# A change to a kernel

A Trainium2 kernel in raw Bass. Each change is traced through the code before it is run; then its result is given, and at the end why.

## The inputs

The reference program's inputs, by name, type and shape:

~~~text
x: float32 [16, 64, 512]
ctx_1024: float32 [16, 1601, 512]
L0_xattn_Wq: float32 [512, 512]
L0_xattn_bq: float32 [512]
L0_xattn_Wkv: float32 [512, 1024]
L0_xattn_bkv: float32 [1024]
L0_xattn_Wout: float32 [512, 512]
L0_xattn_bout: float32 [512]
L0_attn_Wq: float32 [512, 512]
L0_attn_Wk: float32 [512, 512]
L0_attn_Wv: float32 [512, 512]
L0_attn_Wo: float32 [512, 512]
L0_ffn_w1: float32 [8, 2048, 512]
L0_ffn_w2: float32 [8, 512, 1024]
L0_ffn_router_w: float32 [8, 512]
~~~

## The kernel

This version passes the check below. Parts that the changes do not touch are left out, as marked.

~~~python
from contextlib import ExitStack
import concourse.bass as bass
from concourse import mybir
F32 = mybir.dt.float32
F32R = mybir.dt.float32r
U32 = mybir.dt.uint32
I32 = mybir.dt.int32
ALU = mybir.AluOpType
ACT = mybir.ActivationFunctionType
AX = mybir.AxisListType
P = 128
B, LQ, D = 16, 64, 512
LC = 1601
H, HD = 16, 32
SCALE = HD ** -0.5
LN_EPS = 1e-5
LIN_EPS = 1e-6
NT = B * LQ
TT = NT // P
DT = D // P
# ... lines 21 to 23 left out
CW = 256
CHUNKS = 6
CHUNK_W = [CW] * (CHUNKS - 1) + [LC2 - CW * (CHUNKS - 1)]
# ... lines 27 to 30 left out
BANK = 512
BLOCK = 256
SLOTS = (2 * NT + E * (BLOCK - 1)) // BLOCK
# ... lines 34 to 51 left out
UNITS, AT = plan_units()
NU = len(UNITS)
LAST_OF_CHUNK = [max(n for n, u in enumerate(UNITS) if u[1] == c) for c in range(CHUNKS)]
# ... lines 55 to 59 left out
def build(nc, x, ctx, wq, bq, wk, wv, bk, bv, wout, bout, lwq, lwk, lwv, lwo, router, w1, w2, out):
    q_parts = nc.dram_tensor("q_parts", (2, D, NT), F32, kind="Internal").ap()
    attn_t = nc.dram_tensor("attn_t", (D, NT), F32, kind="Internal").ap()
    rows_in = nc.dram_tensor("rows_in", (SLOTS * BLOCK, D), F32, kind="Internal").ap()
    rows_out = nc.dram_tensor("rows_out", (SLOTS * BLOCK, D), F32, kind="Internal").ap()
    with ExitStack() as whole:
        ident = whole.enter_context(nc.sbuf_tensor("ident", [P, P], F32))
        cross_attention(nc, ident, x, ctx, wq, bq, wk, wv, bk, bv, q_parts, attn_t, rows_in, rows_out)
        x2 = whole.enter_context(nc.sbuf_tensor("x2", [P, TT, D], F32))
        weight = whole.enter_context(nc.sbuf_tensor("weight", [P, TT, 8], F32))
        place = whole.enter_context(nc.sbuf_tensor("place", [P, 2, TT], U32))
        slot_expert = whole.enter_context(nc.sbuf_tensor("slot_expert", [1, SLOTS + 1], I32))
        slot_pairs = whole.enter_context(nc.sbuf_tensor("slot_pairs", [1, 1], I32))
        linear_attention(nc, ident, x, attn_t, wout, bout, lwq, lwk, lwv, lwo, router,
                         x2, weight, place, slot_expert, slot_pairs, rows_in)
        experts(nc, ident, x2, weight, place, slot_expert, slot_pairs, rows_in, rows_out, w1, w2, out)
def cross_attention(nc, ident, x, ctx, wq, bq, wk, wv, bk, bv, q_parts, attn_t, rows_in, rows_out):
# ... lines 77 to 211 stand in the diff
        k_t = [sb(f"k_t{i}", [P, DT, LC2]) for i in range(2)]
        v = [sb(f"v{i}", [P, JT, D]) for i in range(2)]
# ... lines 214 to 220 stand in the diff
        row_sum = sb("row_sum", [P, 2])
        row_inv = sb("row_inv", [P, 2])
# ... lines 223 to 233 stand in the diff
        zeroed = sem("zeroed")
        q_loaded = [sem("q_loaded0"), sem("q_loaded1")]
        k_hi_done, k_lo_done, v_hi_done, v_lo_done = sem("k_hi_done"), sem("k_lo_done"), sem("v_hi_done"), sem("v_lo_done")
        scores_done, max_done, neg_done, exp_done = sem("scores_done"), sem("max_done"), sem("neg_done"), sem("exp_done")
# ... lines 238 to 242 left out
        pieces = SLOTS * BLOCK * D // piece // (B - 1)
        rows_flat = rows_in.rearrange("n d -> (n d)").rearrange("(k p c) -> k p c", p=P, c=RB * P // 2)
        SC = [(c * BANK, min(BANK, LC2 - c * BANK)) for c in range(4)]
        TG = [list(range(g * 4, min(g * 4 + 4, JT))) for g in range(4)]
# ... lines 247 to 252 stand in the diff
            with engine.Fori(0, (B - 2) // 2) as i:
                batch(i * 2 + 1, 1, True)
                batch(i * 2 + 2, 0, True)
            batch(B - 1, 1, False)
# ... lines 257 to 260 left out
        def splits_at(b, p, kv):
            found = []
            for c in range(CHUNKS):
# ... lines 264 to 270 left out
        def _(sp):
            def load_ctx(b, c):
                n = CHUNKS * b + c
                if positive(n - 1):
                    sp.wait_ge(ctx_lo_done, n - 1)
                w = DT * CHUNK_W[c]
                sp.dma_start(ctx_raw[c % 2][:, 0:w], ctx[b, :, bass.ds(DT * CW * c, w)] if isinstance(b, int)
                             else ctx[bass.ds(b, 1), :, DT * CW * c:DT * CW * c + w].rearrange("a p n -> p (a n)")
                             ).then_inc(ctx_loaded[c % 2], 16)
            def load_q(b, half):
                for part in range(2):
                    for e in range(2):
                        for copy in range(2):
# ... lines 284 to 286 left out
                            sp.dma_start(q_blocks[half][row:row + HD, :, part, LQ * e:LQ * e + LQ].bitcast(F32), src
                                         ).then_inc(q_loaded[half], 16)
            def batch(b, par, kv):
                if not kv:
                    tail = rows_out[(2 * PAIRS_MIN + 3) * BLOCK:, :].rearrange("(p r) d -> p (r d)", p=P)
                    w = zeros.shape[1]
                    sp.dma_start(tail.rearrange("p (r c) -> p r c", c=w),
                                 zeros[:].unsqueeze(1).to_broadcast([P, tail.shape[1] // w, w])).then_inc(tail_zeroed, 16)
                for p in range(PAIRS):
                    if p == 1 and positive(b):
                        sp.wait_ge(o_done, PAIRS * b)
                        sp.dma_start(attn_t.rearrange("(g p) n -> p g n", p=P)[:, :, bass.ds((b - 1) * LQ, LQ)],
                                     o_t[:]).then_inc(o_stored, 16)
                    if kv:
                        for k in range(pieces * p // PAIRS, pieces * (p + 1) // PAIRS):
                            sp.dma_start(rows_flat[bass.ds(b * pieces + k, 1)].rearrange("a p c -> (a p) c"), zeros[:]
                                         ).then_inc(rows_zeroed, 16)
                        for b_of, c in splits_at(b, p, kv):
                            load_ctx(b_of, c)
# ... lines 306 to 318 stand in the diff
            sp.wait_ge(o_stored, 16 * B)
            sp.wait_ge(rows_zeroed, 16 * pieces * (B - 1))
            sp.wait_ge(tail_zeroed, 16)
        @block.gpsimd
        def _(pool):
            def split_ctx(b, c, ks):
                n = CHUNKS * b + c
                w = DT * CHUNK_W[c]
                pool.wait_ge(ctx_hi_done, n + 1)
                if positive(ks):
                    pool.wait_ge(k_lo_done, ks)
                nc.gpsimd.tensor_tensor(ctx_lo[c % 2][:, 0:w], ctx_raw[c % 2][:, 0:w],
                                        ctx_hi[c % 2][:, 0:w].bitcast(F32), ALU.subtract).then_inc(ctx_lo_done, 1)
# ... lines 332 to 340 left out
            def batch(b, par, kv):
                chunks = CHUNKS * (b + 1) + (2 if isinstance(b, int) and b == 0 else 1)
                for p in range(PAIRS):
# ... lines 344 to 348 left out
                    nc.gpsimd.tensor_tensor(v_parts[:, :, 1, :], v[par][:, :, 64 * p:64 * p + 64],
                                            v_parts[:, :, 0, :].bitcast(F32), ALU.subtract).then_inc(v_lo_done, 1)
                    for b_of, c in splits_at(b, p, kv):
                        split_ctx(b_of, c, ks)
                        chunks = chunks + 1
# ... lines 354 to 359 stand in the diff
            for par in range(2):
                pool.wait_ge(zeroed, 3 + par)
                nc.gpsimd.memset(v[par][64:128, JT - 1, :], 0.0).then_inc(zeroed, 1)
            pool.wait_ge(zeroed, 5)
            for c in range(CHUNKS + 2):
                split_ctx(c // CHUNKS, c % CHUNKS, 0)
            for p in range(2):
                split_k(0, 0, p, CHUNKS + 2)
            over_batches(pool, batch)
        @block.vector
        def _(dve):
            def split_ctx(b, c):
                n = CHUNKS * b + c
                w = DT * CHUNK_W[c]
                dve.wait_ge(ctx_loaded[c % 2], (b * (CHUNKS // 2) + c // 2 + 1) * 16)
                if positive(n - 1):
                    before, at = (b, c - 2) if c >= 2 else (b - 1, c - 2 + CHUNKS)
                    dve.wait_ge(kv_done, NU * before + LAST_OF_CHUNK[at] + 1)
                nc.vector.tensor_copy(ctx_hi[c % 2][:, 0:w], ctx_raw[c % 2][:, 0:w]).then_inc(ctx_hi_done, 1)
            def split_k(b, par, p):
                s, g = p % 2, p // 2
                if p % 2 == 0:
                    dve.wait_ge(kv_copied, NU * b + K_WHOLE[p] + 1)
# ... lines 383 to 387 left out
            def outputs(n, p):
                s, g = p % 2, p // 2
                dve.wait_ge(pv_done, n + 1)
                for part in range(2):
                    nc.vector.tensor_reduce(o_sum[:, part, :], ps_o[64 * part:64 * part + 64, 0:2].rearrange("p h c -> p c h"),
                                            AX.X, ALU.add).then_inc(o_halves, 1)
                dve.wait_ge(o_halves, (n + 1) * 2)
                for e in range(2):
                    own = slice(HD * e, HD * e + HD)
                    ins = nc.vector.scalar_tensor_tensor(
                        out=o_t[64 * s + HD * e:64 * s + HD * e + HD, g, :], in0=o_sum[own, 0, LQ * e:LQ * e + LQ],
                        scalar=bv_sb[own, p:p + 1], in1=o_sum[own, 1, LQ * e:LQ * e + LQ], op0=ALU.add, op1=ALU.add)
                ins.then_inc(o_done, 1)
            def guard(n, p):
                q = p % 2
                dve.wait_ge(scores_done, n + 1)
                nc.vector.tensor_reduce(row_max[:, q:q + 1], ps_s[:, 0:LC], AX.X, ALU.max).then_inc(max_done, 1)
                dve.wait_ge(max_done, n + 1)
                nc.vector.tensor_scalar(neg_max[:, q:q + 1], row_max[:, q:q + 1], -SCALE, None, ALU.mult
                                        ).then_inc(neg_done, 1)
            def normalise(n, p):
                q = p % 2
# ... lines 410 to 416 stand in the diff
                dve.wait_ge(pt_hi_done, n * NG + g + 1)
                nc.vector.tensor_tensor(probs_t[0:m, j:j + k, 1, :], ps_turned[g][0:m, 0:k, :],
                                        probs_t[0:m, j:j + k, 0, :].bitcast(F32), ALU.subtract).then_inc(pt_lo_done, 1)
            def batch(b, par, kv):
                for p in range(PAIRS):
# ... lines 422 to 428 left out
                    for b_of, c in splits_at(b, p, kv):
                        split_ctx(b_of, c)
# ... lines 431 to 434 left out
                    rest(n, 3)
                    if two_on and p != PAIRS - 2:
                        split_k(*two_on)
                    if one_on:
# ... lines 439 to 446 stand in the diff
            split_k(0, 0, 1)
            normalise(0, 0)
            over_batches(dve, batch)
            outputs(PAIRS * B - 1, PAIRS - 1)
        @block.scalar
        def _(act):
            def copy_unit(b, par, n):
                kind, c, which = UNITS[n]
                bank = (NU * par + n) % 2
                act.wait_ge(kv_done, NU * b + n + 1)
                if n == 0 and not (isinstance(b, int) and b < 2):
                    act.wait_ge(k_lo_done, PAIRS * (b - 1))
                    act.wait_ge(v_lo_done, PAIRS * (b - 1))
                if kind == "K":
                    w = CHUNK_W[c]
                    nc.scalar.activation(k_t[par][:, which, CW * c:CW * c + w], ps_kv[bank][:, 0:w], ACT.Identity,
                                         bias=bk_sb[:, which:which + 1]).then_inc(kv_copied, 1)
                else:
                    m = rows(which)
                    nc.scalar.copy(v[par][0:m, which, :], ps_kv[bank][0:m, :]).then_inc(kv_copied, 1)
            def copy_group(n, p, g):
# ... lines 468 to 470 left out
                    act.wait_ge(pv_done, n)
                nc.scalar.copy(probs_t[0:m, j:j + k, 0, :], ps_turned[g][0:m, 0:k, :]).then_inc(pt_hi_done, 1)
            def exponent(n, p):
                q = p % 2
# ... lines 475 to 481 stand in the diff
                if p == 0:
                    act.wait_ge(kv_copied, NU * (b + 1))
                if positive(n):
                    act.wait_ge(pv_done, n)
                nc.scalar.copy(v_parts[:, :, 0, :], v[par][:, :, 64 * p:64 * p + 64]).then_inc(v_hi_done, 1)
            def batch(b, par, kv):
                for p in range(PAIRS):
                    n = PAIRS * b + p
                    for g in range(NG):
                        copy_group(n, p, g)
                        if g == 0:
                            round_v(b, par, p)
                        if g == NG - 1 and later(b, par, p, 1):
# ... lines 495 to 503 stand in the diff
        def _(pe):
            def unit(b, par, n):
                kind, c, which = UNITS[n]
                bank = ps_kv[(NU * par + n) % 2]
                if n == 0 or UNITS[n - 1][1] != c:
                    pe.wait_ge(ctx_lo_done, CHUNKS * b + c + 1)
                total = NU * b + n
# ... lines 511 to 513 left out
                for k in range(DT):
                    hi = ctx_hi[c % 2][:, k * w:(k + 1) * w]
                    lo = ctx_lo[c % 2][:, k * w:(k + 1) * w]
# ... lines 517 to 530 left out
            def scores(b, p):
                n = PAIRS * b + p
                half = p // 4
                pe.wait_ge(k_lo_done, n + 1)
                if p % 4 == 0:
                    pe.wait_ge(q_loaded[half], 128 * (b + 1))
# ... lines 537 to 553 left out
            def turn(n, q, g):
# ... lines 555 to 565 left out
            def batch(b, par, kv):
                for p in range(PAIRS):
                    n = PAIRS * b + p
                    one_on = later(b, par, p, 1)
                    def beside(gap):
                        for u in AT[p][gap] if kv else ():
                            unit(b + 1, 1 - par, u)
                    turn(n, p % 2, 0)
                    beside(0)
                    turn(n, p % 2, 1)
                    beside(1)
                    turn(n, p % 2, 2)
                    if one_on:
                        scores(one_on[0], one_on[2])
                    turn(n, p % 2, 3)
# ... lines 581 to 588 stand in the diff
                     x2, weight, place, slot_expert, slot_pairs, rows_in):
    with ExitStack() as mem:
        def sb(name, shape, dt=F32):
            return mem.enter_context(nc.sbuf_tensor(name, shape, dt))
        def sem(name):
            return mem.enter_context(nc.semaphore(name))
        xs = sb("xs2", [P, TT, D])
        o_t = sb("o_t2", [P, DT, NT])
        xn = sb("xn2", [P, TT, D])
        xn_t = sb("xn_t2", [P, DT, NT])
# ... lines 599 to 601 left out
        stats = sb("stats2", [P, TT, 6])
        mean_var = sb("mean_var2", [P, TT, 2])
        std = sb("std2", [P, TT])
        rstd = sb("rstd2", [P, TT])
        q_t = sb("lq_t", [P, DT, NT])
# ... lines 607 to 625 left out
        before = sb("before", [P, P])
# ... lines 627 to 642 left out
        def norm_rows(eng, t, source_ready, source, sems):
            stats_done, aggr_done, var_done, std_done, rstd_done, xn_done = sems
            if t < TT:
                source_ready(t)
                nc.vector.bn_stats(stats[:, t, :], source[:, t, :]).then_inc(stats_done, 1)
                eng.wait_ge(stats_done, t + 1)
                nc.vector.bn_aggr(mean_var[:, t, :], stats[:, t, :]).then_inc(aggr_done, 1)
                eng.wait_ge(aggr_done, t + 1)
                nc.vector.tensor_scalar(std[:, t:t + 1], mean_var[:, t, 1:2], LN_EPS, None, ALU.add).then_inc(var_done, 1)
            if t >= 1:
                r = t - 1
                eng.wait_ge(std_done, r + 1)
                nc.vector.reciprocal(rstd[:, r:r + 1], std[:, r:r + 1]).then_inc(rstd_done, 1)
                eng.wait_ge(rstd_done, r + 1)
                nc.vector.tensor_scalar(xn[:, r, :], source[:, r, :], mean_var[:, r, 0:1], rstd[:, r:r + 1],
                                        ALU.subtract, ALU.mult).then_inc(xn_done, 1)
        with ExitStack() as stage:
            def sem(name):
                return stage.enter_context(nc.semaphore("c1_" + name))
            o_loaded = [sem(f"o_loaded{i}") for i in range(4)]
            x_loaded = [sem(f"x_loaded{i}") for i in range(4)]
            bias_loaded = sem("bias_loaded")
# ... lines 665 to 667 left out
            norm_sems = [sem(n) for n in ("stats", "aggr", "var", "std", "rstd", "xn")]
            turned, xnt_done = sem("turned"), sem("xnt_done")
            block = stage.enter_context(nc.Block())
            @block.sync
            def _(sp):
                sp.dma_start(w_sb["wout"][:], wout.rearrange("(t p) n -> p t n", p=P)).then_inc(w_loaded["wout"], 16)
                for i in range(4):
                    part = slice(i * NT // 4, (i + 1) * NT // 4)
                    sp.dma_start(o_t[:, :, part], attn_t.rearrange("(g p) n -> p g n", p=P)[:, :, part]
                                 ).then_inc(o_loaded[i], 16)
                    if i == 0:
                        sp.dma_start(bout_sb[:], bout).then_inc(bias_loaded, 16)
                    sp.dma_start(xs[:, 2 * i:2 * i + 2, :], x.rearrange("(t p) d -> p t d", p=P)[:, 2 * i:2 * i + 2, :]
                                 ).then_inc(x_loaded[i], 16)
                for name, w in (("lwq", lwq), ("lwk", lwk), ("lwv", lwv), ("lwo", lwo)):
                    sp.dma_start(w_sb[name][:], w.rearrange("(t p) n -> p t n", p=P)).then_inc(w_loaded[name], 16)
                sp.dma_start(router_sb[:], router.rearrange("p (t e) -> p t e", t=DT)).then_inc(router_loaded, 16)
                for name in ("lwq", "lwk", "lwv", "lwo"):
                    sp.wait_ge(w_loaded[name], 16)
                sp.wait_ge(router_loaded, 16)
            @block.scalar
            def _(act):
                for t in range(TT + 1):
                    if t < TT:
                        act.wait_ge(norm_sems[2], t + 1)
                        nc.scalar.activation(std[:, t:t + 1], std[:, t:t + 1], ACT.Sqrt).then_inc(norm_sems[3], 1)
                    if t >= 1:
                        act.wait_ge(turned, t)
                        nc.scalar.copy(xn_t[:, :, (t - 1) * P:t * P],
                                       ps[2 + (t - 1) % 2][:].rearrange("p (k c) -> p k c", k=DT)).then_inc(xnt_done, 1)
            @block.vector
            def _(dve):
                def add_bias(t):
                    dve.wait_ge(x_loaded[t // 2], 16)
                    nc.vector.tensor_tensor(xs[:, t, :], xs[:, t, :], bout_sb[:], ALU.add).then_inc(x_biased, 1)
                def ready(t):
                    if t + 2 < TT:
                        add_bias(t + 2)
                    dve.wait_ge(proj_done, t + 1)
                    dve.wait_ge(x_biased, t + 1)
                    nc.vector.tensor_tensor(x2[:, t, :], ps[t % 2][:], xs[:, t, :], ALU.add).then_inc(x_added, 1)
                    dve.wait_ge(x_added, t + 1)
                dve.wait_ge(bias_loaded, 16)
                for t in range(2):
                    add_bias(t)
                for t in range(TT + 1):
                    norm_rows(dve, t, ready, x2, norm_sems)
            @block.tensor
            def _(pe):
                pe.wait_ge(w_loaded["wout"], 16)
                for t in range(TT + 2):
# ... lines 719 to 726 left out
                    if t >= 2:
                        r = t - 2
                        pe.wait_ge(norm_sems[5], r + 1)
                        if r >= 2:
                            pe.wait_ge(xnt_done, r - 1)
# ... lines 732 to 734 left out
                        last.then_inc(turned, 1)
        with ExitStack() as stage:
            def sem(name):
                return stage.enter_context(nc.semaphore("c2_" + name))
# ... lines 739 to 744 left out
            norm_sems = [sem(n) for n in ("stats", "aggr", "var", "std", "rstd", "xn")]
            turned, xnt_done = sem("turned"), sem("xnt_done")
            block = stage.enter_context(nc.Block())
# ... lines 748 to 758 left out
            def _(pe):
                for n in range(NF):
                    if n >= 4:
                        pe.wait_ge(mapped, n - 3)
                    for k in range(DT):
                        if n < TT:
                            g, half = n // 2, n % 2
# ... lines 766 to 771 left out
                for t in range(TT + TURN):
# ... lines 773 to 809 left out
                    if 0 <= r < TT:
                        pe.wait_ge(att_done, r + 1)
                        if r - (TURN - ATT_T) >= 1:
                            pe.wait_ge(xnt_done, r - (TURN - ATT_T))
# ... lines 814 to 829 left out
                    if 0 <= r < TT:
                        pe.wait_ge(norm_sems[5], r + 1)
                        pe.wait_ge(att_copied, min(TT, r + 1 + TURN - ATT_T))
                        if r >= 1:
                            pe.wait_ge(xnt_done, r)
# ... lines 835 to 837 left out
                        last.then_inc(turned, 1)
            @block.vector
            def _(dve):
                for i in range(2):
                    nc.vector.memset(v_two[i][:], 0.0).then_inc(zero_done, 1)
                for buf in (same_head, head_of, ones_two):
                    nc.vector.memset(buf[:], 0.0).then_inc(zero_done, 1)
# ... lines 845 to 851 left out
                for n in range(NF + 1):
# ... lines 853 to 857 left out
                    if n >= 1:
                        r = n - 1
                        dve.wait_ge(expo_done, r + 1)
                        nc.vector.scalar_tensor_tensor(out=mapped_to(r), in0=ps_map[r % 4], scalar=0.0,
                                                       in1=expo[r % 2][:], op0=ALU.max, op1=ALU.add).then_inc(mapped, 1)
# ... lines 863 to 901 left out
            def _(act):
# ... lines 903 to 934 left out
            def _(pool):
                nc.gpsimd.iota(lane[:], pattern=[[1, E]], base=0, channel_multiplier=0,
                               allow_small_or_imprecise_dtypes=True)
        with ExitStack() as stage:
            def sem(name):
                return stage.enter_context(nc.semaphore("c3_" + name))
# ... lines 941 to 945 left out
            block = stage.enter_context(nc.Block())
            @block.tensor
            def _(pe):
                for t in range(TT):
                    for k in range(DT):
                        last = nc.tensor.matmul(ps[2][:, t * E:(t + 1) * E], xn_t[:, k, t * P:(t + 1) * P],
                                                router_sb[:, k, :], start=(k == 0), stop=(k == DT - 1))
                last.then_inc(gated, 1)
                pe.wait_ge(consts, 3)
                pe.wait_ge(chosen_done, 1)
                picks = chosen[:].rearrange("p t e -> p (t e)")
                nc.tensor.matmul(ps[0][:, 0:TT * E], before[:], picks, start=True, stop=True)
                nc.tensor.matmul(ps[1][:, 0:TT * E], all_ones[:], picks, start=True, stop=True).then_inc(ranked, 1)
            @block.vector
            def _(dve):
# ... lines 961 to 1018 left out
            def _(pool):
                nc.gpsimd.memset(all_ones[:], 1.0).then_inc(consts, 1)
                nc.gpsimd.iota(slot[:], pattern=[[1, SLOTS + 1]], base=0, channel_multiplier=0,
                               allow_small_or_imprecise_dtypes=True).then_inc(consts, 1)
                pool.wait_ge(consts, 2)
                nc.gpsimd.affine_select(out=before[:], in_=all_ones[:], compare_op=ALU.is_gt, fill=0.0, base=0,
                                        pattern=[[1, P]], channel_multiplier=-1).then_inc(consts, 1)
                pool.wait_ge(placed, 1)
                for t in range(TT):
                    for k in range(2):
                        nc.gpsimd.indirect_dma_start(
                            out=rows_in, out_offset=bass.IndirectOffsetOnAxis(ap=place[:, k, t:t + 1], axis=0),
                            in_=xn[:, t, :], in_offset=None).then_inc(dispatched, 16)
                pool.wait_ge(dispatched, 16 * 2 * TT)
            @block.scalar
            def _(act):
                act.wait_ge(gneg_done, 1)
                for t in range(TT):
                    nc.scalar.activation(logits[:, t, :], ps[2][:, t * E:(t + 1) * E], ACT.Exp, bias=small[:, 1, t:t + 1],
                                         accum_out=small[:, 2, t:t + 1]).then_inc(gexp_done, 1)
def experts(nc, ident, x2, weight, place, slot_expert, slot_pairs, rows_in, rows_out, w1, w2, out):
    with ExitStack() as mem:
        def sb(name, shape, dt=F32):
            return mem.enter_context(nc.sbuf_tensor(name, shape, dt))
        def sem(name):
            return mem.enter_context(nc.semaphore("e_" + name))
        RAW = 4
# ... lines 1046 to 1077 left out
        block = mem.enter_context(nc.Block())
# ... lines 1079 to 1089 left out
        def _(sp):
# ... lines 1091 to 1116 left out
        def _(pool):
            def slot(s, par, turn, last):
                for c in range(NW2):
                    pool.wait_ge(w2_hi_done, NW2 * s + c + 1)
                    nc.gpsimd.tensor_tensor(w2_lo[par][:, WC * c:WC * c + WC, :], w2_raw[c % 2][:],
                                            w2_hi[par][:, WC * c:WC * c + WC, :].bitcast(F32), ALU.subtract
                                            ).then_inc(w2_lo_done, 1)
            end = over_slots(pool, slot)
            for r in range(RB):
                pool.wait_ge(down_stored[r], 16 * (end + 1))
            nc.gpsimd.tensor_tensor(stored_mark[:], ident[:, 0:1], ident[:, 1:2], ALU.subtract).then_inc(all_stored, 1)
            pool.wait_ge(all_stored, 1)
            for t in range(TT):
                for k in range(2):
                    n = 2 * t + k
                    if n >= TAKEN:
                        pool.wait_ge(weighed, n - TAKEN + 1)
                    nc.gpsimd.indirect_dma_start(
                        out=taken[n % TAKEN][:], out_offset=None, in_=rows_out,
                        in_offset=bass.IndirectOffsetOnAxis(ap=place[:, k, t:t + 1], axis=0)).then_inc(taken_done[n % TAKEN], 16)
        @block.scalar
        def _(act):
# ... lines 1139 to 1198 left out
        def _(dve):
# ... lines 1200 to 1242 left out
        def _(pe):
# ... lines 1244 to 1251 left out
            def up(s, par, u):
# ... lines 1253 to 1258 left out
                for side in range(2):
                    for k in range(DT):
                        hi, lo = w1_hi[u % RAW][:, k, side, :], w1_lo[u % RAW][:, k, side, :]
# ... lines 1262 to 1292 left out
def kernel(x, ctx_1024, L0_xattn_Wq, L0_xattn_bq, L0_xattn_Wkv, L0_xattn_bkv, L0_xattn_Wout, L0_xattn_bout,
# ... lines 1294 to 1299 left out
    ctx = np.zeros((B + 1, DT, P, LC2), np.float32)
    ctx[:B, :, :, :LC] = np.asarray(ctx_1024).transpose(0, 2, 1).reshape(B, DT, P, LC)
    ctx = np.concatenate([ctx[:, :, :, c * CW:c * CW + CHUNK_W[c]].transpose(0, 2, 1, 3).reshape(B + 1, P, -1)
# ... lines 1303 to 1321 left out
    args.append(nc.dram_tensor(_OUT, (NT, D), F32, kind="ExternalOutput").ap())
# ... lines 1323 to 1326 left out
~~~

## The check

Each version is built for the chip and then run in the instruction-level simulator with its race detector on. The run must end, and the outputs must be finite and agree with the reference within bounds. A version can fail by a data race, a semaphore race, a deadlock, NaN or inf, wrong values, a read of memory that it has not written, or a refusal by the build. The simulator fills memory that was never written with NaN and refuses most reads of bytes that still belong to an earlier tile.

## Change 1, to the kernel above

~~~diff
--- before.py
+++ after.py
@@ -77,135 +77,19 @@
     with ExitStack() as mem:
         def sb(name, shape, dt=F32):
             return mem.enter_context(nc.sbuf_tensor(name, shape, dt))
+        def sem(name):
+            return mem.enter_context(nc.semaphore(name))
         wk_hi = sb("wk_hi", [P, DT, D], F32R)
         wk_lo = sb("wk_lo", [P, DT, D], F32R)
         wv_hi = sb("wv_hi", [P, DT, D], F32R)
         wv_lo = sb("wv_lo", [P, DT, D], F32R)
+        bq_sb = sb("bq_sb", [P, DT])
         bk_sb = sb("bk_sb", [P, DT])
         bv_sb = sb("bv_sb", [2 * HD, PAIRS])
-        queries(nc, ident, x, wq, bq, wk, wv, bk, bv, wk_hi, wk_lo, wv_hi, wv_lo, bk_sb, bv_sb, q_parts)
-        attend(nc, ident, ctx, wk_hi, wk_lo, wv_hi, wv_lo, bk_sb, bv_sb, q_parts, attn_t, rows_in, rows_out)
-def queries(nc, ident, x, wq, bq, wk, wv, bk, bv, wk_hi, wk_lo, wv_hi, wv_lo, bk_sb, bv_sb, q_parts):
-    with ExitStack() as mem:
-        def sb(name, shape, dt=F32):
-            return mem.enter_context(nc.sbuf_tensor(name, shape, dt))
-        def sem(name):
-            return mem.enter_context(nc.semaphore(name))
-        xs = sb("xs", [P, TT, D])
-        xn = sb("xn", [P, TT, D])
-        xn_t = sb("xn_t", [P, DT, NT])
-        wq_sb = sb("wq_sb", [P, DT, D])
-        wk_raw = sb("wk_raw", [P, DT, D])
-        wv_raw = sb("wv_raw", [P, DT, D])
-        bq_sb = sb("bq_sb", [P, DT])
         stats = sb("stats", [P, TT, 6])
         mean_var = sb("mean_var", [P, TT, 2])
         std = sb("std", [P, TT])
         rstd = sb("rstd", [P, TT])
-        q_t = sb("q_t", [P, DT, NT])
-        q_hi = sb("q_hi", [P, DT, NT], F32R)
-        q_lo = sb("q_lo", [P, DT, NT], F32R)
-        ps_t = [mem.enter_context(nc.psum_tensor(f"ps_t{i}", [P, DT, P], F32)) for i in range(2)]
-        ps_q = [mem.enter_context(nc.psum_tensor(f"ps_q{i}", [P, BANK], F32)) for i in range(2)]
-        x_loaded = [sem(f"x_loaded{i}") for i in range(4)]
-        wq_loaded, bias_loaded = sem("wq_loaded"), sem("bias_loaded")
-        wk_loaded, wv_loaded = sem("wk_loaded"), sem("wv_loaded")
-        ident_zero, ident_made = sem("ident_zero"), sem("ident_made")
-        stats_done, var_done, std_done, rstd_done = sem("stats_done"), sem("var_done"), sem("std_done"), sem("rstd_done")
-        xn_done, transposed, xnt_done = sem("xn_done"), sem("transposed"), sem("xnt_done")
-        q_done, q_copied, q_hi_done, q_lo_done = sem("q_done"), sem("q_copied"), sem("q_hi_done"), sem("q_lo_done")
-        w_hi_done, w_lo_done, q_stored = sem("w_hi_done"), sem("w_lo_done"), sem("q_stored")
-        block = mem.enter_context(nc.Block())
-        @block.sync
-        def _(sp):
-            xv = x.rearrange("(t p) d -> p t d", p=P)
-            for i in range(4):
-                sp.dma_start(xs[:, 2 * i:2 * i + 2, :], xv[:, 2 * i:2 * i + 2, :]).then_inc(x_loaded[i], 16)
-            sp.dma_start(wq_sb[:], wq.rearrange("(t p) n -> p t n", p=P)).then_inc(wq_loaded, 16)
-            sp.dma_start(bq_sb[:], bq).then_inc(bias_loaded, 16)
-            sp.dma_start(bk_sb[:], bk).then_inc(bias_loaded, 16)
-            sp.dma_start(bv_sb[:], bv).then_inc(bias_loaded, 16)
-            sp.dma_start(wk_raw[:], wk.rearrange("(t p) n -> p t n", p=P)).then_inc(wk_loaded, 16)
-            sp.dma_start(wv_raw[:], wv.rearrange("(t p) n -> p t n", p=P)).then_inc(wv_loaded, 16)
-            sp.wait_ge(q_hi_done, 1)
-            sp.dma_start(q_parts[0].rearrange("(g p) n -> p g n", p=P), q_hi[:].bitcast(F32)).then_inc(q_stored, 16)
-            sp.wait_ge(q_lo_done, 1)
-            sp.dma_start(q_parts[1].rearrange("(g p) n -> p g n", p=P), q_lo[:].bitcast(F32)).then_inc(q_stored, 16)
-            sp.wait_ge(q_stored, 32)
-        @block.gpsimd
-        def _(pool):
-            nc.gpsimd.memset(ident[:], 0.0).then_inc(ident_zero, 1)
-            pool.wait_ge(ident_zero, 1)
-            nc.gpsimd.affine_select(out=ident[:], in_=ident[:], compare_op=ALU.not_equal, fill=1.0, base=0,
-                                    pattern=[[-1, P]], channel_multiplier=1).then_inc(ident_made, 1)
-            pool.wait_ge(wk_loaded, 16)
-            pool.wait_ge(w_hi_done, 1)
-            nc.gpsimd.tensor_tensor(wk_lo[:], wk_raw[:], wk_hi[:].bitcast(F32), ALU.subtract).then_inc(w_lo_done, 1)
-            pool.wait_ge(wv_loaded, 16)
-            pool.wait_ge(w_hi_done, 2)
-            nc.gpsimd.tensor_tensor(wv_lo[:], wv_raw[:], wv_hi[:].bitcast(F32), ALU.subtract).then_inc(w_lo_done, 1)
-        @block.vector
-        def _(dve):
-            for t in range(TT):
-                dve.wait_ge(x_loaded[t // 2], 16)
-                nc.vector.bn_stats(stats[:, t, :], xs[:, t, :]).then_inc(stats_done, 1)
-                dve.wait_ge(stats_done, t + 1)
-                nc.vector.bn_aggr(mean_var[:, t, :], stats[:, t, :]).then_inc(var_done, 1)
-            dve.wait_ge(var_done, TT)
-            nc.vector.tensor_scalar(std[:], mean_var[:, :, 1], LN_EPS, None, ALU.add).then_inc(var_done, 1)
-            dve.wait_ge(std_done, 1)
-            nc.vector.reciprocal(rstd[:], std[:]).then_inc(rstd_done, 1)
-            dve.wait_ge(rstd_done, 1)
-            for t in range(TT):
-                nc.vector.tensor_scalar(xn[:, t, :], xs[:, t, :], mean_var[:, t, 0:1], rstd[:, t:t + 1],
-                                        ALU.subtract, ALU.mult).then_inc(xn_done, 1)
-            dve.wait_ge(wk_loaded, 16)
-            nc.vector.tensor_copy(wk_hi[:], wk_raw[:]).then_inc(w_hi_done, 1)
-            dve.wait_ge(wv_loaded, 16)
-            nc.vector.tensor_copy(wv_hi[:], wv_raw[:]).then_inc(w_hi_done, 1)
-            dve.wait_ge(q_copied, 2 * DT)
-            nc.vector.tensor_copy(q_hi[:], q_t[:]).then_inc(q_hi_done, 1)
-            dve.wait_ge(q_hi_done, 1)
-            nc.vector.tensor_tensor(q_lo[:], q_t[:], q_hi[:].bitcast(F32), ALU.subtract).then_inc(q_lo_done, 1)
-        @block.scalar
-        def _(act):
-            act.wait_ge(var_done, TT + 1)
-            nc.scalar.activation(std[:], std[:], ACT.Sqrt).then_inc(std_done, 1)
-            for t in range(TT):
-                act.wait_ge(transposed, t + 1)
-                nc.scalar.copy(xn_t[:, :, t * P:(t + 1) * P], ps_t[t % 2][:]).then_inc(xnt_done, 1)
-            act.wait_ge(bias_loaded, 48)
-            for n in range(2 * DT):
-                g, half = n // 2, n % 2
-                act.wait_ge(q_done, n + 1)
-                nc.scalar.activation(q_t[:, g, half * BANK:(half + 1) * BANK], ps_q[n % 2][:], ACT.Identity,
-                                     bias=bq_sb[:, g:g + 1]).then_inc(q_copied, 1)
-        @block.tensor
-        def _(pe):
-            pe.wait_ge(ident_made, 1)
-            for t in range(TT):
-                pe.wait_ge(xn_done, t + 1)
-                if t >= 2:
-                    pe.wait_ge(xnt_done, t - 1)
-                for k in range(DT):
-                    last = nc.tensor.transpose(ps_t[t % 2][:, k, :], xn[:, t, k * P:(k + 1) * P], ident[:])
-                last.then_inc(transposed, 1)
-            pe.wait_ge(xnt_done, TT)
-            pe.wait_ge(wq_loaded, 16)
-            for n in range(2 * DT):
-                g, half = n // 2, n % 2
-                if n >= 2:
-                    pe.wait_ge(q_copied, n - 1)
-                for k in range(DT):
-                    last = nc.tensor.matmul(ps_q[n % 2][:], wq_sb[:, k, g * P:(g + 1) * P],
-                                            xn_t[:, k, half * BANK:(half + 1) * BANK], start=(k == 0), stop=(k == DT - 1))
-                last.then_inc(q_done, 1)
-def attend(nc, ident, ctx, wk_hi, wk_lo, wv_hi, wv_lo, bk_sb, bv_sb, q_parts, attn_t, rows_in, rows_out):
-    with ExitStack() as mem:
-        def sb(name, shape, dt=F32):
-            return mem.enter_context(nc.sbuf_tensor(name, shape, dt))
-        def sem(name):
-            return mem.enter_context(nc.semaphore(name))
         ctx_raw = [sb(f"ctx_raw{i}", [P, DT * CHUNK_MAX]) for i in range(2)]
         ctx_hi = [sb(f"ctx_hi{i}", [P, DT * CHUNK_MAX], F32R) for i in range(2)]
         ctx_lo = [sb(f"ctx_lo{i}", [P, DT * CHUNK_MAX], F32R) for i in range(2)]
@@ -214,7 +98,8 @@
         k_parts = sb("k_parts", [P, LC2], F32R)
         v_parts = sb("v_parts", [P, JT, 2, 2 * HD], F32R)
         q_blocks = [sb(f"q_blocks{i}", [P, PAIRS // 2, 2, P], F32R) for i in range(2)]
-        probs = [sb(f"probs{i}", [P, LC]) for i in range(2)]
+        probs_both = sb("probs_both", [P, 2 * LC])
+        probs = [probs_both[:, i * LC:(i + 1) * LC] for i in range(2)]
         probs_t = sb("probs_t", [P, JT, 2, P], F32R)
         row_max = sb("row_max", [P, 2])
         neg_max = sb("neg_max", [P, 2])
@@ -223,11 +108,29 @@
         o_sum = sb("o_sum", [2 * HD, 2, P])
         o_t = sb("o_t", [P, DT, LQ])
         zeros = sb("zeros", [P, RB * P // 2])
+        k_room, v_room = k_t[1][:].rearrange("p g n -> p (g n)"), v[1][:].rearrange("p t n -> p (t n)")
+        q_room = probs_t[:].rearrange("p t i n -> p (t i n)")
+        xs = k_room[:, 0:TT * D].rearrange("p (t d) -> p t d", t=TT)
+        wq_sb = k_room[:, TT * D:(TT + DT) * D].rearrange("p (t d) -> p t d", t=DT)
+        xn_t = v_room[:, 0:DT * NT].rearrange("p (t n) -> p t n", t=DT)
+        wk_raw = v_room[:, DT * NT:DT * (NT + D)].rearrange("p (t d) -> p t d", t=DT)
+        wv_raw = probs_both[:, 0:DT * D].rearrange("p (t d) -> p t d", t=DT)
+        q_hi = [q_room[:, i * BANK:(i + 1) * BANK] for i in range(2)]
+        q_lo = [q_room[:, (2 + i) * BANK:(3 + i) * BANK] for i in range(2)]
         ps_s = mem.enter_context(nc.psum_tensor("ps_s", [P, 4 * BANK], F32))
         ps_kv = [mem.enter_context(nc.psum_tensor(f"ps_kv{i}", [P, BANK], F32)) for i in range(2)]
         ps_pt = mem.enter_context(nc.psum_tensor("ps_pt", [P, 4, P], F32))
         ps_o = mem.enter_context(nc.psum_tensor("ps_o", [P, 4, P], F32))
         ps_turned = [ps_pt, ps_o, ps_pt, ps_pt]
+        x_loaded = [sem(f"x_loaded{i}") for i in range(4)]
+        wq_loaded, bias_loaded = sem("wq_loaded"), sem("bias_loaded")
+        wk_loaded, wv_loaded = sem("wk_loaded"), sem("wv_loaded")
+        ident_zero, ident_made = sem("ident_zero"), sem("ident_made")
+        stats_done, var_done, std_done, rstd_done = sem("stats_done"), sem("var_done"), sem("std_done"), sem("rstd_done")
+        xn_done, turned, xnt_done = sem("xn_done"), sem("turned"), sem("xnt_done")
+        q_done, q_hi_done, q_lo_done = sem("q_done"), sem("q_hi_done"), sem("q_lo_done")
+        q_stored = [[sem(f"q_{part}_stored{i}") for i in range(2)] for part in ("hi", "lo")]
+        w_hi_done, w_lo_done = sem("w_hi_done"), sem("w_lo_done")
         ctx_loaded = [sem("ctx_loaded0"), sem("ctx_loaded1")]
         ctx_hi_done, ctx_lo_done = sem("ctx_hi_done"), sem("ctx_lo_done")
         kv_done, kv_copied = sem("kv_done"), sem("kv_copied")
@@ -247,6 +150,15 @@
         NG = len(TG)
         def rows(j):
             return TAIL if j == JT - 1 else P
+        TURN_FROM, QUERY_FROM = 8, 16
+        NQ = 2 * DT
+        def start_steps():
+            for u in range(NU):
+                yield "unit", u
+                if TURN_FROM <= u < TURN_FROM + TT:
+                    yield "turn", u - TURN_FROM
+                if QUERY_FROM <= u < QUERY_FROM + NQ:
+                    yield "query", u - QUERY_FROM
         block = mem.enter_context(nc.Block())
         def over_batches(engine, batch):
             batch(0, 0, True)
@@ -306,13 +218,34 @@
                         if p in (4, PAIRS - 1):
                             sp.wait_ge(scores_done, PAIRS * b + (PAIRS // 2 if p == 4 else PAIRS))
                             load_q(b + 1, 0 if p == 4 else 1)
-            for c in range(2):
+            sp.dma_start(wk_raw, wk.rearrange("(t p) n -> p t n", p=P)).then_inc(wk_loaded, 16)
+            load_ctx(0, 0)
+            sp.dma_start(bk_sb[:], bk).then_inc(bias_loaded, 16)
+            sp.dma_start(bv_sb[:], bv).then_inc(bias_loaded, 16)
+            sp.dma_start(bq_sb[:], bq).then_inc(bias_loaded, 16)
+            sp.dma_start(wv_raw, wv.rearrange("(t p) n -> p t n", p=P)).then_inc(wv_loaded, 16)
+            xv = x.rearrange("(t p) d -> p t d", p=P)
+            for i in range(4):
+                sp.dma_start(xs[:, 2 * i:2 * i + 2, :], xv[:, 2 * i:2 * i + 2, :]).then_inc(x_loaded[i], 16)
+            load_ctx(0, 1)
+            sp.dma_start(wq_sb, wq.rearrange("(t p) n -> p t n", p=P)).then_inc(wq_loaded, 16)
+            for c in range(2, CHUNKS):
                 load_ctx(0, c)
+            for n in range(NQ):
+                g, half = n // 2, n % 2
+                if n == NQ // 2:
+                    load_ctx(1, 0)
+                for part, (done, buf) in enumerate(((q_hi_done, q_hi), (q_lo_done, q_lo))):
+                    sp.wait_ge(done, n + 1)
+                    sp.dma_start(q_parts[part, g * P:(g + 1) * P, half * BANK:(half + 1) * BANK],
+                                 buf[n % 2].bitcast(F32)).then_inc(q_stored[part][n % 2], 16)
+            for part in range(2):
+                for i in range(2):
+                    sp.wait_ge(q_stored[part][i], NQ // 2 * 16)
             sp.wait_ge(zeroed, 5)
             load_q(0, 0)
             load_q(0, 1)
-            for c in range(2, CHUNKS + 2):
-                load_ctx(c // CHUNKS, c % CHUNKS)
+            load_ctx(1, 1)
             over_batches(sp, batch)
             sp.wait_ge(o_done, PAIRS * B)
             sp.dma_start(attn_t.rearrange("(g p) n -> p g n", p=P)[:, :, (B - 1) * LQ:], o_t[:]).then_inc(o_stored, 16)
@@ -354,6 +287,10 @@
                     if two_on:
                         pool.wait_ge(v_lo_done, n + 1)
                         split_k(*two_on, chunks)
+            nc.gpsimd.memset(ident[:], 0.0).then_inc(ident_zero, 1)
+            pool.wait_ge(ident_zero, 1)
+            nc.gpsimd.affine_select(out=ident[:], in_=ident[:], compare_op=ALU.not_equal, fill=1.0, base=0,
+                                    pattern=[[-1, P]], channel_multiplier=1).then_inc(ident_made, 1)
             nc.gpsimd.memset(zeros[:], 0.0).then_inc(zeroed, 1)
             for half in range(2):
                 nc.gpsimd.memset(q_blocks[half][:].bitcast(F32), 0.0).then_inc(zeroed, 1)
@@ -410,7 +347,7 @@
                 dve.wait_ge(exp_done, n + 1)
                 nc.vector.reciprocal(row_inv[:, q:q + 1], row_sum[:, q:q + 1]).then_inc(inv_done, 1)
                 dve.wait_ge(inv_done, n + 1)
-                nc.vector.tensor_scalar(probs[q][:], probs[q][:], row_inv[:, q:q + 1], None, ALU.mult
+                nc.vector.tensor_scalar(probs[q], probs[q], row_inv[:, q:q + 1], None, ALU.mult
                                         ).then_inc(probs_done, 1)
             def rest(n, g):
                 m, k, j = rows(TG[g][0]), len(TG[g]), TG[g][0]
@@ -439,8 +376,45 @@
                         normalise(n + 1, one_on[2])
                     if two_on and p == PAIRS - 2:
                         split_k(*two_on)
-            for c in range(CHUNKS + 2):
-                split_ctx(c // CHUNKS, c % CHUNKS)
+            def rest_of_weights(i, raw, hi, lo):
+                dve.wait_ge(w_hi_done, i + 1)
+                nc.vector.tensor_tensor(lo[:], raw, hi[:].bitcast(F32), ALU.subtract).then_inc(w_lo_done, 1)
+            def norm_x():
+                for t in range(TT):
+                    dve.wait_ge(x_loaded[t // 2], 16)
+                    nc.vector.bn_stats(stats[:, t, :], xs[:, t, :]).then_inc(stats_done, 1)
+                    dve.wait_ge(stats_done, t + 1)
+                    nc.vector.bn_aggr(mean_var[:, t, :], stats[:, t, :]).then_inc(var_done, 1)
+                dve.wait_ge(var_done, TT)
+                nc.vector.tensor_scalar(std[:], mean_var[:, :, 1], LN_EPS, None, ALU.add).then_inc(var_done, 1)
+                dve.wait_ge(std_done, 1)
+                nc.vector.reciprocal(rstd[:], std[:]).then_inc(rstd_done, 1)
+                dve.wait_ge(rstd_done, 1)
+                for t in range(TT):
+                    nc.vector.tensor_scalar(xs[:, t, :], xs[:, t, :], mean_var[:, t, 0:1], rstd[:, t:t + 1],
+                                            ALU.subtract, ALU.mult).then_inc(xn_done, 1)
+            def rest_of_query(n):
+                dve.wait_ge(q_hi_done, n + 1)
+                if n >= 2:
+                    dve.wait_ge(q_stored[1][n % 2], n // 2 * 16)
+                nc.vector.scalar_tensor_tensor(
+                    out=q_lo[n % 2], in0=ps_s[:, n % 4 * BANK:(n % 4 + 1) * BANK], scalar=bq_sb[:, n // 2:n // 2 + 1],
+                    in1=q_hi[n % 2].bitcast(F32), op0=ALU.add, op1=ALU.subtract).then_inc(q_lo_done, 1)
+            split_ctx(0, 0)
+            rest_of_weights(0, wk_raw, wk_hi, wk_lo)
+            rest_of_weights(1, wv_raw, wv_hi, wv_lo)
+            split_ctx(0, 1)
+            norm_x()
+            split_ctx(0, 2)
+            split_ctx(0, 3)
+            dve.wait_ge(bias_loaded, 48)
+            for n in range(NQ):
+                if QUERY_FROM + n == LAST_OF_CHUNK[2] + 1:
+                    split_ctx(0, 4)
+                rest_of_query(n)
+            split_ctx(0, 5)
+            for c in range(2):
+                split_ctx(1, c)
             dve.wait_ge(zeroed, 5)
             split_k(0, 0, 0)
             guard(0, 0)
@@ -475,7 +449,7 @@
                 act.wait_ge(neg_done, n + 1)
                 if positive(n - 1):
                     act.wait_ge(pt_done, (n - 1) * NG)
-                nc.scalar.activation(probs[q][:], ps_s[:, 0:LC], ACT.Exp, bias=neg_max[:, q:q + 1], scale=SCALE,
+                nc.scalar.activation(probs[q], ps_s[:, 0:LC], ACT.Exp, bias=neg_max[:, q:q + 1], scale=SCALE,
                                      accum_out=row_sum[:, q:q + 1]).then_inc(exp_done, 1)
             def round_v(b, par, p):
                 n = PAIRS * b + p
@@ -495,9 +469,27 @@
                             exponent(n + 1, (p + 1) % PAIRS)
                         for u in (AT[p][g] if g < 2 else AT[p][2] + AT[p][3] if g == NG - 1 else []) if kv else []:
                             copy_unit(b + 1, 1 - par, u)
+            for i, (loaded, raw, hi) in enumerate(((wk_loaded, wk_raw, wk_hi), (wv_loaded, wv_raw, wv_hi))):
+                act.wait_ge(loaded, 16)
+                nc.scalar.copy(hi[:], raw).then_inc(w_hi_done, 1)
             act.wait_ge(zeroed, 5)
-            for u in range(NU):
-                copy_unit(0, 0, u)
+            act.wait_ge(bias_loaded, 48)
+            for kind, k in start_steps():
+                if kind == "unit":
+                    copy_unit(0, 0, k)
+                    if k == TURN_FROM - 3:
+                        act.wait_ge(var_done, TT + 1)
+                        nc.scalar.activation(std[:], std[:], ACT.Sqrt).then_inc(std_done, 1)
+                elif kind == "turn":
+                    act.wait_ge(turned, k + 1)
+                    nc.scalar.copy(xn_t[:, :, k * P:(k + 1) * P], (ps_pt, ps_o)[k % 2][:]).then_inc(xnt_done, 1)
+                else:
+                    act.wait_ge(q_done, k + 1)
+                    if k >= 2:
+                        act.wait_ge(q_lo_done, k - 1)
+                        act.wait_ge(q_stored[0][k % 2], k // 2 * 16)
+                    nc.scalar.activation(q_hi[k % 2], ps_s[:, k % 4 * BANK:(k % 4 + 1) * BANK], ACT.Identity,
+                                         bias=bq_sb[:, k // 2:k // 2 + 1]).then_inc(q_hi_done, 1)
             exponent(0, 0)
             over_batches(act, batch)
         @block.tensor
@@ -581,8 +573,34 @@
                     beside(2)
                     values(n)
                     beside(3)
-            for u in range(NU):
-                unit(0, 0, u)
+            pe.wait_ge(ident_made, 1)
+            for kind, k in start_steps():
+                if kind == "unit":
+                    if k == 0:
+                        pe.wait_ge(w_lo_done, 1)
+                    elif UNITS[k][0] == "V" and UNITS[k][2] == 0:
+                        pe.wait_ge(w_lo_done, 2)
+                    unit(0, 0, k)
+                elif kind == "turn":
+                    pe.wait_ge(xn_done, k + 1)
+                    if k >= 2:
+                        pe.wait_ge(xnt_done, k - 1)
+                    for i in range(DT):
+                        last = nc.tensor.transpose((ps_pt, ps_o)[k % 2][:, i, :], xs[:, k, i * P:(i + 1) * P], ident[:])
+                    last.then_inc(turned, 1)
+                else:
+                    g, half = k // 2, k % 2
+                    if k == 0:
+                        pe.wait_ge(wq_loaded, 16)
+                        pe.wait_ge(xnt_done, TT)
+                    if k >= 4:
+                        pe.wait_ge(q_lo_done, k - 3)
+                    for i in range(DT):
+                        last = nc.tensor.matmul(ps_s[:, k % 4 * BANK:(k % 4 + 1) * BANK], wq_sb[:, i, g * P:(g + 1) * P],
+                                                xn_t[:, i, half * BANK:(half + 1) * BANK],
+                                                start=(i == 0), stop=(i == DT - 1))
+                    last.then_inc(q_done, 1)
+            pe.wait_ge(q_lo_done, NQ)
             scores(0, 0)
             over_batches(pe, batch)
 def linear_attention(nc, ident, x, attn_t, wout, bout, lwq, lwk, lwv, lwo, router,
~~~

### Trace

1. The hunks in order.
 - `queries` and `attend` merge: one stack, one Block. `bq_sb`, `stats`, `mean_var`, `std`, `rstd` join it.
 - `probs` becomes two slices of `probs_both`.
 - Views: `xs`, `wq_sb` on `k_t[1]`; `xn_t`, `wk_raw` on `v[1]`; `wv_raw` on `probs_both`; `q_hi`, `q_lo` on `probs_t`. New semaphores.
 - `start_steps` interleaves units, turns and queries.
 - sync: new load order, per-query stores, `load_ctx(1, 0)` inside the store loop.
 - gpsimd: `ident` made first.
 - vector: weight remainders, `norm_x`, `rest_of_query`, `split_ctx` calls spread out.
 - scalar: weight rounding, `Sqrt` after unit 5, turn copies, `q_hi`.
 - tensor: turns into `ps_pt`/`ps_o`, queries into `ps_s` banks `k % 4`.

2. Extents of the views. With 13 row tiles, `v[1]` has 6656 columns: `xn_t` 0 to 4096, `wk_raw` 4096 to 6144. Pool's memset of `v[par][64:128, JT - 1, :]` starts at 12*512 = 6144. They touch but do not overlap. `k_t[1]` has at least 4*1601 = 6404 columns, and the views end at 12*512 = 6144. `probs_both` has 3202 against 2048. `probs_t` has 3328 against 4*512 = 2048. All fit.

3. Space. The removed stage's large buffers are now views or gone. Growth is 16 + 192 + 64 + 32 + 32 = 336 bytes per partition. The full total depends on lines left out (`LC2`, unseen buffers), so no exact sum can be formed. PSUM stays at 4 + 2 + 1 + 1 = 8 banks.

4. Weights. ACT waits `loaded` 16, writes `hi[:]`, raises `w_hi_done`. DVE waits `w_hi_done` i + 1, writes `lo`, raises `w_lo_done`. PE waits 1 before unit 0 and 2 before the V unit with `which` 0. The order of UNITS is left out; K before V and tile 0 first is consistent with the waits. DVE's read of `raw` is ordered after the load through ACT's wait.

5. Norm and turns. Can `norm_x` stall the start? DVE has already done `split_ctx(0, 0)`, both remainders and `split_ctx(0, 1)`. It then waits `std_done`. ACT gives that after `copy_unit(0, 0, 5)`, with `var_done` at 9. The first six units need only `ctx_lo_done` 2 and the weights, and DVE's part of both is already done. No cycle. Turn 0 comes after unit 8 and waits `xn_done` 1; turn 2 waits `xnt_done` 1, which frees `ps_pt`; turn 7 waits 6. The in-place write of `xs` follows every `bn_stats`, since DVE has waited `stats_done` for each t and then `var_done`.

6. Context chunks. `split_ctx(0, 2)` waits `kv_done` 8 and `split_ctx(0, 3)` 12; PE reaches unit 11 with turns 0 to 3 done, needing only `norm_x`. Sync's loads for c = 2, 3, 4, 5 wait `ctx_lo_done` 1, 2, 3, 4. The last needs chunk 3's split, which needs `kv_done` 12 and no query store. No cycle with the store loop behind it.

7. The fourth chunk. With six units per chunk, `LAST_OF_CHUNK[2]` is 17, so the branch fires at n = 2. There `kv_done` 18 is needed. PE runs unit 16, query 0, unit 17, query 1. Unit 18 needs `ctx_lo_done` 4, already available. Does ACT hold unit 17? Its order is unit 16, query 0, unit 17, query 1, and the first two queries wait only `q_done`. Closed. At sync's n = 4, `load_ctx(1, 0)` waits `ctx_lo_done` 5, from the split that precedes `rest_of_query(2)`. Closed.

8. Last chunks. `split_ctx(0, 5)` after query 7 waits `kv_done` 26; units 24 and 25 follow query 7 on PE and need at most `ctx_lo_done` 5. Unit 30 then needs `ctx_lo_done` 6. `split_ctx(1, 0)` waits 30, `split_ctx(1, 1)` waits 37 and the load that follows both `load_q` calls. Those need `q_stored` and `zeroed` 5 only. Its own wait is `ctx_lo_done` 6. It terminates.

9. Query buffers. `q_hi[0]` is rewritten at k = 2 after `q_lo_done` 1 (DVE has read it) and `q_stored[0][0]` 16 (the store has read it). k = 7 waits 6 and 3*16 = 48. `q_lo` waits `q_stored[1]` the same way. Could two stores share a semaphore in flight? Store 2 is issued after `q_hi_done` 3, which required 16 on that semaphore, so at most one is in flight on each. The Trainium skill (DMA: Bandwidth & Descriptors) says two in-flight DMAs on one semaphore can satisfy a wait early; that does not arise. The three bias loads share `bias_loaded`, but both waits are for the total, 48.

10. `ps_s` banks. ACT reads bank k % 4, then DVE after `q_hi_done`, so their reads of one bank are ordered. PE rewrites at k = 4 after `q_lo_done` 1, at k = 7 after 4. `scores(0, 0)` follows `q_lo_done` 8. The PSUM page's bank collision rule is met. `scalar_tensor_tensor` takes one PSUM tensor, one SBUF tensor and a pointer scalar, all at partition 0: legal.

11. Who overwrites the views next? `copy_unit(1, 1, u)` writes `k_t[1]` and `v[1]` with no k/v-lo wait for b = 1, only `kv_done`. That PE unit follows PE's waits on `xn_done`, `wq_loaded`, `xnt_done` and `w_lo_done`, and its own transposes and query matmuls; the skill says matmuls complete in program order. So `xs`, `wq_sb`, `xn_t` and `wk_raw` are all finished.

12. `exponent(0, 0)` writes `probs[0]` over `wv_raw`. It waits `neg_done`, behind `scores_done`, behind PE's `w_lo_done` 2. `exponent(1)`, touching the rest, comes later. ACT's `copy_group` writes `probs_t` over `q_hi` and `q_lo`: it depends on the turn of `probs`, hence on `scores(0, 0)`, hence on `q_loaded` 128, issued only after sync waited all four `q_stored` at 64. The same chain orders the loads from `q_parts` behind their stores.

13. Lost with the removed Block: its closing barrier. `ident` is now covered by `ident_made` on PE, `bk_sb` and `bq_sb` by ACT's 48, `bq_sb` and `bv_sb` by DVE's 48. `probs[q]` without `[:]` is a slice already and can be sliced again by the unseen turn lines; a 4-byte start at 1601*4 is element aligned.

14. Weighing: no fault stands in the printed lines. The riskiest new access is ACT writing `k_t[1]`/`v[1]` for batch 1 over `xs` and `xn_t`; it is closed by `act.wait_ge(kv_done, NU * b + n + 1)` behind PE's in-order queries. Remaining doubt lies in the left-out unit order and the space total. The forecast is a pass.

Verdict before the run: it passes the check (chance of passing: 84 in 100).

### Result

The version passed the check.

## Why change 1 passed

A near version failed with a semaphore race:

~~~text
SemaphoreRace: Activation (I-2284) waits for semaphore $120 q_stored >= 32, which can be met by SP (I-73) (incremented it to 16), SP (I-75) (incremented it to 32) and also by SP (I-77) (incremented it to 48), SP (I-79) (incremented it to 64): on hardware the wait may pass after either.
~~~

From that version to this one:

~~~diff
--- before.py
+++ after.py
@@ -129,5 +129,6 @@
         stats_done, var_done, std_done, rstd_done = sem("stats_done"), sem("var_done"), sem("std_done"), sem("rstd_done")
         xn_done, turned, xnt_done = sem("xn_done"), sem("turned"), sem("xnt_done")
-        q_done, q_hi_done, q_lo_done, q_stored = sem("q_done"), sem("q_hi_done"), sem("q_lo_done"), sem("q_stored")
+        q_done, q_hi_done, q_lo_done = sem("q_done"), sem("q_hi_done"), sem("q_lo_done")
+        q_stored = [[sem(f"q_{part}_stored{i}") for i in range(2)] for part in ("hi", "lo")]
         w_hi_done, w_lo_done = sem("w_hi_done"), sem("w_lo_done")
         ctx_loaded = [sem("ctx_loaded0"), sem("ctx_loaded1")]
@@ -238,6 +239,8 @@
                     sp.wait_ge(done, n + 1)
                     sp.dma_start(q_parts[part, g * P:(g + 1) * P, half * BANK:(half + 1) * BANK],
-                                 buf[n % 2].bitcast(F32)).then_inc(q_stored, 16)
-            sp.wait_ge(q_stored, 2 * NQ * 16)
+                                 buf[n % 2].bitcast(F32)).then_inc(q_stored[part][n % 2], 16)
+            for part in range(2):
+                for i in range(2):
+                    sp.wait_ge(q_stored[part][i], NQ // 2 * 16)
             sp.wait_ge(zeroed, 5)
             load_q(0, 0)
@@ -394,5 +397,5 @@
                 dve.wait_ge(q_hi_done, n + 1)
                 if n >= 2:
-                    dve.wait_ge(q_stored, 2 * 16 * (n - 1))
+                    dve.wait_ge(q_stored[1][n % 2], n // 2 * 16)
                 nc.vector.scalar_tensor_tensor(
                     out=q_lo[n % 2], in0=ps_s[:, n % 4 * BANK:(n % 4 + 1) * BANK], scalar=bq_sb[:, n // 2:n // 2 + 1],
@@ -484,5 +487,6 @@
                     act.wait_ge(q_done, k + 1)
                     if k >= 2:
-                        act.wait_ge(q_stored, 2 * 16 * (k - 1))
+                        act.wait_ge(q_lo_done, k - 1)
+                        act.wait_ge(q_stored[0][k % 2], k // 2 * 16)
                     nc.scalar.activation(q_hi[k % 2], ps_s[:, k % 4 * BANK:(k % 4 + 1) * BANK], ACT.Identity,
                                          bias=bq_sb[:, k // 2:k // 2 + 1]).then_inc(q_hi_done, 1)
~~~

The weakest place is the reuse of the two-slot buffers `q_hi` and `q_lo` while SP is still storing them. In the near version all stores raised one `q_stored`. ACT, before rewriting `q_hi[0]` for query 2, waited for 32, meaning both stores of query 0. SP does not wait for those before issuing query 1's stores, so four stores could be in flight. The message lists them: I-73 and I-75 reach 32, and I-77 and I-79 go on to 64. Their partial increments can fill the count, as the Trainium skill's DMA page says of two DMAs sharing a semaphore.

This version increments `q_stored[part][n % 2]`, one semaphore per buffer. Query 2's hi store is issued after `q_hi_done` 3, and ACT raises that only after `act.wait_ge(q_stored[0][k % 2], k // 2 * 16)` has seen 16. Each semaphore therefore has at most one store in flight; DVE's wait on `q_stored[1][n % 2]` does the same for `q_lo`. The old combined count also implied that DVE had finished reading `q_hi`; the added `act.wait_ge(q_lo_done, k - 1)` now states it. SP's final waits at 64 on all four come before `load_q`. The rule comes from the message and the skill page. The pass itself shows only the simulator's verdict.

On a chip. No chip run of this version is shown, and a pass in the simulator leaves that open.

The trace in hindsight. The forecast was right. Step 9 decided it: it asked whether two stores share a semaphore in flight and closed it with `q_hi_done` 3 behind a wait for 16.

Step 6 is false in one detail: "PE reaches unit 11 with turns 0 to 3 done". `start_steps` yields unit 11 before turn 3, so only turns 0 to 2 precede it. The absence of a cycle still stands.

Step 4 rested on the left-out order of UNITS, step 13 on unseen lines that slice `probs[q]`, and step 3 could form no total. The pass settles for the build and simulator that space and these operands are accepted and that the unit order works.

To carry over. When stores from a two-slot buffer guard its reuse, check that each wait's count can be met only by the intended stores: list which DMAs on that semaphore may already be issued. If one semaphore per buffer replaces a combined count, check that the other reader of the buffer is still waited for.
